# A change to a kernel

A Trainium2 kernel in raw Bass. Each change is traced through the code before it is run; then its result is given, and at the end why.

## The inputs

The reference program's inputs, by name, type and shape:

~~~text
L0_attn_hidden_states: float32 [1, 1024, 256]
L0_attn_ln1_w: float32 [256]
L0_attn_W_in: float32 [256, 770]
L0_attn_conv_w: float32 [4, 512]
L0_attn_conv_b: float32 [512]
L0_attn_dt_bias: float32 [2]
L0_attn_A_log: float32 [2]
L0_attn_D: float32 [2]
L0_attn_norm_w: float32 [256]
L0_attn_W_out: float32 [256, 256]
L0_attn_ln2_w: float32 [256]
L0_attn_w1: float32 [256, 1024]
L0_attn_w3: float32 [256, 1024]
L0_attn_w2: float32 [1024, 256]
L0_ffn_factors: float32 [8, 256, 256]
L0_ffn_bias: float32 [256]
L1_attn_W_Q: float32 [32, 256, 64]
L1_attn_W_K: float32 [8, 256, 64]
L1_attn_W_V: float32 [8, 256, 64]
L1_attn_W_O: float32 [8, 64, 256]
L1_ffn_gate_w: float32 [8, 256]
L1_ffn_w1: float32 [8, 704, 256]
L1_ffn_w3: float32 [8, 704, 256]
L1_ffn_w2: float32 [8, 256, 704]
~~~

## The kernel

This version passes the check below. Parts that the changes do not touch are left out, as marked.

~~~python
from contextlib import ExitStack
import numpy as np
import concourse.bass as bass
from concourse import mybir
F32 = mybir.dt.float32
F32R = mybir.dt.float32r
BF16 = mybir.dt.bfloat16
I32 = mybir.dt.int32
U32 = mybir.dt.uint32
ALU = mybir.AluOpType
ACT = mybir.ActivationFunctionType
AX_X = mybir.AxisListType.X
P = 128
T = 1024
TT = T // P
D = 256
KD = D // P
GT = 4
GROUPS = TT // GT
GW = GT * P
# ... lines 21 to 29 left out
DH = 64
QH = 32 // HEADS
QKV = HEADS * DH
QB = QKV // P
E = 8
I = 704
# ... lines 36 to 48 left out
def build(nc, x_in, small_in, const_in, w_in, w_out, f_w13, f_w2, factors, ffn_bias, wq, wk, wv, wo,
          gate, m_w1, m_w3, m_w2, m_w2t, out):
    slots_in = nc.dram_tensor("expert_in", [SLOT_TILES * P, SLOT_W], F32, kind="Internal").ap()
    with ExitStack() as ctx:
# ... lines 53 to 71 left out
        FAC_AT = -(-KD * N_IN // 8) * 8
        WQ_AT = FAC_AT + RANK * KD * D
        qkv_w = [view(overlay(name, below, 3 * KD * QKV), 0, 3, KD * QKV)
                 for name, below in (("qkv_w_hi", WQ_AT + KD * QKV), ("qkv_w_lo", FAC_AT + KD * D))]
        hT_lo = view(overlay("hT_lo", WQ_AT + QH * KD * QKV + KD * T, KD * T), 0, KD, T)
# ... lines 77 to 81 left out
        at = 0
        win_sb = view(early, at, KD, N_IN); at += FAC_AT
        fac_sb = view(early, at, RANK, KD * D); at += RANK * KD * D
        wq_sb = view(early, at, QH, KD * QKV); at += QH * KD * QKV
        zs = view(early, at, KD, T); kv_at = at; at += KD * T
        yg = view(early, at, KD, T); at += KD * T
        xpad = view(early, at, CONV_BLOCKS, T + TAPS - 1); ffn_a = [view(early, at, FB, GW)]
        at += CONV_BLOCKS * (T + TAPS - 1)
        cv = view(early, at, CONV_BLOCKS, T); ffn_a.append(view(early, at, FB, GW))
        at += CONV_BLOCKS * T
        assert at <= 2 * E * KD * I
        mixed_w = view(early, FAC_AT, KD, D)
        qkv_src = [early[:, c:c + KD * QKV] for c in (WQ_AT, kv_at, kv_at + KD * QKV)]
        ew1 = view(early, 0, E, KD * I)
        ew3 = view(early, E * KD * I, E, KD * I)
        at = 0
        fw13 = mid[:, at:at + 2 * KD * FF].rearrange("p (w k n) -> p w k n", w=2, k=KD); at += 2 * KD * FF
        fw2 = view(mid, at, FB, D); at += FB * D
        wout_sb = view(mid, at, KD, D); at += KD * D
        tok = view(mid, at, 2, 2 * P); at += 4 * P
        ddx = view(mid, at, 2, H_SSD * P); at += 4 * P
        ramp = view(mid, at, 2, H_SSD * P); at += 4 * P
        decays = view(mid, at, 2, 4 * P); at += 8 * P
        mt = view(mid, at, 2, H_SSD * P); at += 4 * P
        ce = view(mid, at, 2, H_SSD * P); at += 4 * P
        sq = view(mid, at, 2, H_SSD * P); at += 4 * P
        state = view(mid, at, 2, H_SSD, P); at += 2 * H_SSD * P
        assert at <= E * IB * D
        qT = view(mid, 0, QB, T)
        v_sb = view(mid, 2 * QB * T, TT, QKV)
# ... lines 112 to 116 left out
        at = 0
        xs = view(work, at, 2, SLOT_W); at += 2 * SLOT_W
        eg = view(work, at, 2, IH); at += I
        ea = view(work, at, 2, I); at += 2 * I
        eaT = view(work, at, 2, IB, P); at += 2 * IB * P
        ey = view(work, at, 2, D); at += 2 * D
        assert at <= 7 * 1024
# ... lines 124 to 136 left out
        mhalf = sb("mhalf", TT)
# ... lines 138 to 145 left out
        psums = sb("psums", TT * HEADS)
# ... lines 147 to 169 left out
        with nc.sbuf_tensor("rows", [P, 2 * TT * D + KD * T + TT * SLOT_W], F32) as rows_t:
# ... lines 171 to 174 left out
            hT = view(hT_t, 0, KD, T)
# ... lines 176 to 181 left out
        split_w = [[view(split_t, (w * 2 + part) * KD * I, KD, I) for part in range(2)] for w in range(2)]
        xsT_t = sb("xsT", 4 * D, F32R)
        xsT = [[view(xsT_t, (2 * part + b) * D, KD, P) for b in range(2)] for part in range(2)]
        ps = ctx.enter_context(nc.psum_tensor("ps", [P, 8, 512], F32))
        s_x = [sem(f"x_loaded{g}") for g in range(GROUPS)]
# ... lines 187 to 194 left out
        s_pool0 = sem("pool_constants")
        s_var, s_rstd, s_hh, s_tr, s_hT = (sem(n) for n in (
            "variance", "rstd", "normalised", "transposed", "feature_major"))
# ... lines 198 to 209 left out
        s_xr = sem("x_plus_residual")
        s_gu, s_sg, s_fa, s_fo, s_x1 = (sem(n) for n in (
            "ffn_gate_up", "ffn_silu", "ffn_act", "ffn_out", "x1"))
        s_fsum, s_wqsum = sem("factors_summed"), sem("wq_summed")
        s_xb, s_mx, s_x2 = sem("x_plus_bias"), sem("mixing"), sem("x2")
# ... lines 215 to 222 left out
        s_slots, s_scat, s_table, s_dest = sem("slots"), sem("scattered"), sem("tile_table"), sem("destinations")
        s_now, s_idle = sem("slot_tails_ready"), sem("pool_waited")
        s_xs = [sem(f"slot_tile_loaded{b}") for b in range(2)]
        s_ext, s_exT, s_eg, s_eu, s_esg, s_ea = (sem(n) for n in (
            "slot_tile_transposed", "slot_tile_T", "expert_gate", "expert_up", "expert_silu", "expert_act"))
        s_eat, s_eaa, s_ead, s_ey, s_eyc = (sem(n) for n in (
            "act_transposed", "act_T_scalar", "act_T_vector", "expert_y", "expert_y_copied"))
        s_eys = sem("expert_y_scattered")
        s_xhi, s_eid = sem("slot_tile_hi"), sem("tile_experts")
        s_hTlo, s_fwhi, s_fwlo = sem("feature_major_lo"), sem("ffn_w_hi"), sem("ffn_w_lo")
        s_pwhi, s_pwlo = sem("qkv_w_hi"), sem("qkv_w_lo")
        s_whi = [sem(f"expert_w{w}_hi") for w in (1, 3)]
        s_wlo = [sem(f"expert_w{w}_lo") for w in (1, 3)]
# ... lines 236 to 241 stand in the diff
        def scalar_fills(q):
            return sum(is_k(i) or i % 2 == 0 for i in range(q + 1))
        def vector_fills(q):
            return sum(is_k(i) or i % 2 == 1 for i in range(q + 1))
        def qv_dst(q):
            g, j = divmod(q, 12)
            if j < 4:
                return qT[:, j, g * GW:(g + 1) * GW], float(DH) ** -0.5
            return v_sb[:, g * GT + j - 8, :], 1.0
        def k_parts(q):
            g, j = divmod(q, 12)
            c = slice(g * GW, (g + 1) * GW)
            for h in range(2):
                half, other = slice(h * DH, (h + 1) * DH), slice((1 - h) * DH, (2 - h) * DH)
                n = 2 * (j - 4) + h
# ... lines 257 to 262 stand in the diff
        @block.sync
        def _(sp):
            xv = x_in.rearrange("(t p) d -> p t d", p=P)
            for g in range(GROUPS):
                sp.dma_start(x[:, g * GT:(g + 1) * GT, :], xv[:, g * GT:(g + 1) * GT, :]).then_inc(s_x[g], 16)
            sp.dma_start(win_sb, w_in.rearrange("(k p) n -> p k n", p=P)).then_inc(s_win, 16)
            sp.dma_start(wout_sb, w_out.rearrange("(k p) n -> p k n", p=P)).then_inc(s_mixw, 16)
            sp.dma_start(fac_sb, factors).then_inc(s_fac, 16)
            sp.dma_start(wq_sb, wq).then_inc(s_wq, 16)
            sp.dma_start(fw13, f_w13).then_inc(s_ffnw, 16)
            sp.dma_start(fw2, f_w2.rearrange("(f p) n -> p f n", p=P)).then_inc(s_ffnw, 16)
            sp.dma_start(bias_sb[:, :], ffn_bias).then_inc(s_gate, 16)
# ... lines 275 to 283 left out
            sp.wait_ge(s_x1, TT)
# ... lines 285 to 328 left out
        def _(pool):
            n_pool = [0]
            def link(ins):
                n_pool[0] += 1
                ins.then_inc(s_pool, 1)
                pool.wait_ge(s_pool, n_pool[0])
            nc.gpsimd.memset(mhalf[:, :], -0.5).then_inc(s_pool0, 1)
            nc.gpsimd.memset(xpad[:, :, 0:TAPS - 1], 0.0).then_inc(s_pool0, 1)
            pool.wait_ge(s_pool0, 2)
            nc.gpsimd.memset(pad[:, 0:D], 0.0)
            nc.gpsimd.memset(pad[:, D + 1:D + 2], -1.0)
            nc.gpsimd.memset(pad[:, D + 2:], 0.0)
            def by_head(a):
                return a.rearrange("p (h l) -> p h l", h=H_SSD)
# ... lines 343 to 349 stand in the diff
                    pool.wait_ge(s_var2, g + 1)
                    nc.gpsimd.tensor_tensor(rstd2[:, c], veps2[:, c], mhalf[:, c],
                                            ALU.pow).then_inc(s_rstd2, 1)
            for g in range(GROUPS):
                rstds(PH_MIX, g)
            pool.wait_ge(s_const, 16)
            nc.gpsimd.tensor_copy(pad[:, D:D + 1], cst[:, C_TOKEN + TT:C_TOKEN + TT + 1]).then_inc(s_pad, 1)
            pool.wait_ge(s_fac, 16)
            for r in range(1, RANK):
                link(nc.gpsimd.tensor_tensor(fac_sb[:, 0], fac_sb[:, 0], fac_sb[:, r], ALU.add))
            nc.gpsimd.tensor_scalar(fac_sb[:, 0], fac_sb[:, 0], float(1.0 / np.sqrt(RANK)), None,
                                    ALU.mult).then_inc(s_fsum, 1)
# ... lines 362 to 383 left out
            nc.gpsimd.tensor_tensor(rstd2[:, :], veps2[:, :], mhalf[:, :], ALU.pow).then_inc(s_yr, 1)
            for g in range(GROUPS):
                rstds(PH_FFN, g)
            for t in range(TT):
                pool.wait_ge(s_r2, t + 1)
                nc.gpsimd.tensor_tensor(x[:, t, :], x[:, t, :], xn[:, t, :], ALU.add).then_inc(s_xr, 1)
            pool.wait_ge(s_wq, 16)
            for r in range(1, QH):
                ins = nc.gpsimd.tensor_tensor(wq_sb[:, 0], wq_sb[:, 0], wq_sb[:, r], ALU.add)
                if r < QH - 1:
                    link(ins)
            ins.then_inc(s_wqsum, 1)
            pool.wait_ge(s_gate, 32)
# ... lines 397 to 405 stand in the diff
                if m >= HEADS // 2:
                    pool.wait_ge(s_sc, 2 * (m - HEADS // 2) + 2)
                for h in range(2):
                    half, other = slice(h * DH, (h + 1) * DH), slice((1 - h) * DH, (2 - h) * DH)
                    nc.gpsimd.tensor_copy(q_split[half, 2 * pair + h, :],
                                          qT[half, pair, i * P:(i + 1) * P]).then_inc(s_qhi, 1)
                pool.wait_ge(s_qhi, 2 * m + 2)
                for h in range(2):
                    half, other = slice(h * DH, (h + 1) * DH), slice((1 - h) * DH, (2 - h) * DH)
                    nc.gpsimd.tensor_tensor(q_split[other, 2 * pair + h, :], qT[half, pair, i * P:(i + 1) * P],
                                            q_split[half, 2 * pair + h, :].bitcast(F32), ALU.subtract).then_inc(s_qs, 1)
                    pool.wait_ge(s_qs, 2 * m + h + 1)
            pool.wait_ge(s_padded, (E + 1) * 16)
            pool.wait_ge(s_rstd, GROUPS * PH_MOE)
# ... lines 420 to 423 left out
            for i in range(TT + 2):
# ... lines 425 to 434 left out
                if 1 <= i <= TT:
                    t = i - 1
                    pool.wait_ge(s_var, GROUPS * PH_MOE + t + 1)
                    nc.gpsimd.tensor_tensor(rstd[:, t:t + 1], veps[:, t:t + 1], mhalf[:, t:t + 1],
                                            ALU.pow).then_inc(s_rstd, 1)
                    pool.wait_ge(s_rstd, GROUPS * PH_MOE + t + 1)
# ... lines 441 to 445 left out
            def return_rows(i, b, first=False):
# ... lines 447 to 450 left out
                nc.gpsimd.tensor_tensor(rstd2[:, 0:1], mhalf[:, 0:1], mhalf[:, 0:1], ALU.mult).then_inc(s_idle, 1)
                nc.gpsimd.indirect_dma_start(
                    out=out, out_offset=bass.IndirectOffsetOnAxis(ap=dest_now[:, b:b + 1], axis=0),
                    in_=ey[:, b], in_offset=None, compute_op=ALU.add).then_inc(s_eys, 16)
            pool.wait_ge(s_out, (TT + 1) * 16)
            return_rows(0, 0, first=True)
            return_rows(1, 1)
            with pool.Fori(1, LAST // 2) as j:
                for b in range(2):
                    return_rows(2 * j + b, b)
            return_rows(LAST, 0)
        @block.scalar
        def _(act):
            n_act = [0]
            def link(ins):
                n_act[0] += 1
# ... lines 467 to 473 stand in the diff
                        last = nc.scalar.copy(dst, ps[:, k, :])
                    else:
                        last = nc.scalar.activation(dst, ps[:, k, :], ACT.Copy,
                                                    scale=small[:, scale_col + k:scale_col + k + 1])
                last.then_inc(s_hT, 1)
# ... lines 479 to 486 stand in the diff
                g, fb = IN_FILLS[q]
                act.wait_ge(s_proj, q + 1)
                bank = ps[:, 2 + q % 4, :]
                if fb < 2:
                    last = nc.scalar.activation(zs[:, fb, g * GW:(g + 1) * GW], bank, ACT.Silu)
                else:
                    c = fb - 2
                    nc.scalar.copy(xpad[:, c, TAPS - 1 + g * GW:TAPS - 1 + (g + 1) * GW], bank)
                    last = nc.scalar.activation(
                        cv[:, c, g * GW:(g + 1) * GW], bank, ACT.Identity,
                        scale=small[:, C_CONVW + 4 * c + 3:C_CONVW + 4 * c + 4],
                        bias=small[:, C_CONVB + c:C_CONVB + c + 1])
# ... lines 499 to 539 left out
            for f in range(FB):
                c = slice(f * P, (f + 1) * P)
                nc.scalar.copy(fw13_split[0][:, :, c], w13[:, :, c]).then_inc(s_fwhi, 1)
            feature_major(PH_FFN, 0, C_LN2)
            for q in range(GROUPS * FB):
                if FB + 2 <= q < FB + 5:
                    if q == FB + 2:
                        act.wait_ge(s_wqsum, 1)
                        act.wait_ge(s_kv, 32)
                        act.wait_ge(s_fsum, 1)
                    nc.scalar.copy(qkv_w[0][:, q - FB - 2, :], qkv_src[q - FB - 2]).then_inc(s_pwhi, 1)
                if q == FB:
                    feature_major(PH_FFN, 1, C_LN2)
                act.wait_ge(s_gu, q + 1)
# ... lines 554 to 563 stand in the diff
                    act.wait_ge(s_qkv, q + 1)
                    for half, hi, hi_other, lo in k_parts(q):
                        nc.scalar.copy(hi, ps[half, 2 + q % 6, :])
                        last = nc.scalar.copy(hi_other, ps[half, 2 + q % 6, :])
                    last.then_inc(s_qa, 1)
                elif q % 2 == 0:
                    act.wait_ge(s_qkv, q + 1)
                    dst, scale = qv_dst(q)
                    nc.scalar.activation(dst, ps[:, 2 + q % 6, :], ACT.Copy, scale=scale).then_inc(s_qa, 1)
            def attend(u):
                i, n = divmod(u, HEADS)
                w = (i + 1) * P
                act.wait_ge(s_max, u + 1)
# ... lines 577 to 579 left out
                nc.scalar.activation(probs[u % 4][:, 0:w], src, ACT.Exp, bias=nmax[:, u:u + 1],
                                     accum_out=psums[:, u:u + 1]).then_inc(s_pr, 1)
# ... lines 582 to 620 left out
            def expert_y(i, b, first=False):
# ... lines 622 to 625 left out
                nc.scalar.activation(ey[:, b], ps[:, 6, 0:D], ACT.Copy, scale=w_now[:, b:b + 1]).then_inc(s_eyc, 1)
# ... lines 627 to 634 left out
            def next_weights(i, first=False):
# ... lines 636 to 643 left out
                nc.scalar.copy(idle_act[:, 0:1], mhalf[:, 0:1])
# ... lines 645 to 649 left out
            nc.scalar.copy(idle_act[:, 1:2], mhalf[:, 0:1])
# ... lines 651 to 673 left out
        def _(dve):
# ... lines 675 to 680 left out
            def variances(ph, src, g):
                for t in range(g * GT, (g + 1) * GT):
                    if ph == PH_FFN:
                        dve.wait_ge(s_r2, t + 1)
                    elif ph == PH_FAC:
                        dve.wait_ge(s_x1, t + 1)
                    elif ph == PH_ATT:
                        dve.wait_ge(s_x2, t + 1)
                    ins = V.bn_stats(stats[:, t, :], src[:, t, :])
                link(ins)
                for t in range(g * GT, (g + 1) * GT):
                    ins = V.bn_aggr(mv[:, t, :], stats[:, t, :])
                link(ins)
                c = slice(g * GT, (g + 1) * GT)
                if ph == PH_FFN:
                    link(V.tensor_tensor(veps2[:, c], mv[:, c, 0], mv[:, c, 0], ALU.mult))
                    V.scalar_tensor_tensor(veps[:, c], mv[:, c, 1], EPS, veps2[:, c], ALU.add,
                                           ALU.add).then_inc(s_var, 1)
# ... lines 699 to 708 stand in the diff
                    else:
                        V.tensor_scalar(hh[:, t, :], src[:, t, :], mv[:, t, 0:1], rstd[:, t:t + 1],
                                        ALU.subtract, ALU.mult).then_inc(s_hh, 1)
            for g in range(GROUPS):
                dve.wait_ge(s_x[g], 16)
                variances(PH_MIX, x, g)
            for g in range(GROUPS):
                c = slice(g * GT, (g + 1) * GT)
                dve.wait_ge(s_rstd, g + 1)
# ... lines 718 to 725 stand in the diff
                    V.tensor_scalar(hh[:, t, :], x[:, t, :], mv[:, t, 0:1], rstd2[:, t:t + 1],
                                    ALU.subtract, ALU.mult).then_inc(s_hh, 1)
            for t in range(TT):
                V.tensor_scalar(xn[:, t, :], x[:, t, :], mv[:, t, 0:1], rstd[:, t:t + 1],
                                ALU.subtract, ALU.mult)
            dve.wait_ge(s_const, 16)
            V.tensor_copy(ident_b[:, :], ident)
            for h in range(H_SSD):
                V.tensor_copy(neg_s[:, h * P:(h + 1) * P], cst[:, C_NEGS:C_NEGS + P])
            V.tensor_copy(neg_a[:, :], cst[:, C_NEGA:C_NEGA + P]).then_inc(s_cbf, 1)
            dve.wait_ge(s_small, 16)
            dve.wait_ge(s_mixw, 16)
            for k in range(KD):
# ... lines 739 to 743 left out
            link(V.tensor_tensor(dts[6], ps[:, 6, 64:64 + TT * H_SSD].rearrange("p (t h) -> p t h", h=H_SSD),
                                 row(C_DTB), ALU.add))
            V.scalar_tensor_tensor(dts_t[:, 48:64], dts_t[:, 96:112], -1.0, dts_t[:, 96:112], ALU.mult,
                                   ALU.min).then_inc(s_dtv, 1)
            def convolve(g):
                dve.wait_ge(s_evac, (g + 1) * CONV_BLOCKS)
                for k in range(TAPS - 1):
                    for c in range(CONV_BLOCKS):
# ... lines 752 to 754 left out
                        V.scalar_tensor_tensor(a, xpad[:, c, k + g * GW:k + (g + 1) * GW],
                                               small[:, C_CONVW + 4 * c + k:C_CONVW + 4 * c + k + 1], a,
                                               ALU.mult, ALU.add).then_inc(s_conv, 1)
            convolve(0)
            dve.wait_ge(s_dta, 1)
            V.tensor_scalar(dts[4], dts[3], 1.0, None, ALU.add).then_inc(s_dtv, 1)
            dve.wait_ge(s_dtv, 2)
            link(V.tensor_scalar(dts[7], dts[4], -1.0, None, ALU.add))
            link(V.tensor_scalar(dts[8], dts[7], 0.0, None, ALU.is_equal))
            link(V.tensor_tensor(dts[7], dts[7], dts[8], ALU.add))
# ... lines 765 to 767 left out
            link(V.tensor_tensor(dts[9], dts[9], dts[8], ALU.add))
            link(V.tensor_tensor(dts[9], dts[9], dts[3], ALU.mult))
            V.scalar_tensor_tensor(dts_t[:, 0:16], dts_t[:, 96:112], 0.0, dts_t[:, 144:160], ALU.max,
                                   ALU.add).then_inc(s_dtv, 1)
# ... lines 772 to 790 left out
            for c in range(TT):
                b = c % 2
                if c < TT - 1:
                    masked(c + 1)
                    dve.wait_ge(s_st, c + 1)
                    for h in range(H_SSD):
                        if c == 0:
                            last = V.tensor_copy(state[:, 1, h], ps[:, 5, h * P:(h + 1) * P])
                        else:
                            dve.wait_ge(s_state, c)
                            last = V.scalar_tensor_tensor(state[:, 1 - b, h], state[:, b, h], dec[:, 1, c, h:h + 1],
                                                          ps[:, 5, h * P:(h + 1) * P], ALU.mult, ALU.add)
                    last.then_inc(s_state, 1)
                dve.wait_ge(s_y, c + 1)
                for h in range(H_SSD):
                    ins = V.scalar_tensor_tensor(
                        yg[:, h, c * P:(c + 1) * P], cv[:, 0, c * P:(c + 1) * P], small[:, C_D + h:C_D + h + 1],
                        ps[:, 3 + b, h * P:(h + 1) * P], ALU.mult, ALU.add)
                link(ins)
                V.tensor_tensor(yg[:, :, c * P:(c + 1) * P], yg[:, :, c * P:(c + 1) * P],
                                zs[:, :, c * P:(c + 1) * P], ALU.mult).then_inc(s_yg, 1)
            dve.wait_ge(s_ss, TT)
            V.tensor_scalar(veps2[:, :], ps[:, 7, 0:TT], 1.0 / D, EPS, ALU.mult, ALU.add).then_inc(s_yv, 1)
            dve.wait_ge(s_yr, 1)
            def mixer_residual(g):
                for t in range(g * GT, (g + 1) * GT):
                    dve.wait_ge(s_mo, t + 1)
# ... lines 818 to 824 stand in the diff
                    if ph == PH_FFN:
                        last = V.scalar_tensor_tensor(hT_lo[:, k, c], ps[:, k, :], small[:, C_LN2 + k:C_LN2 + k + 1],
                                                      hi, ALU.mult, ALU.subtract)
                    else:
                        last = V.tensor_tensor(hT_lo[:, k, c], ps[:, k, :], hi, ALU.subtract)
                last.then_inc(s_hTlo, 1)
            def ffn_w_lo(f):
                dve.wait_ge(s_fwhi, f + 1)
                c = slice(f * P, (f + 1) * P)
                V.tensor_tensor(fw13_split[1][:, :, c], fw13.rearrange("p w k n -> p (w k) n")[:, :, c],
                                fw13_split[0][:, :, c].bitcast(F32), ALU.subtract).then_inc(s_fwlo, 1)
            def qkv_w_lo(j):
                dve.wait_ge(s_pwhi, j + 1)
                V.tensor_tensor(qkv_w[1][:, j, :], qkv_src[j], qkv_w[0][:, j, :].bitcast(F32),
                                ALU.subtract).then_inc(s_pwlo, 1)
            def swiglu(g):
                for f in range(FB):
                    if g == 1 and 3 <= f < 6:
                        qkv_w_lo(f - 3)
                    q = g * FB + f
                    dve.wait_ge(s_sg, q + 1)
                    V.tensor_tensor(ffn_a[g][:, f, :], sgate[q % 2], ps[:, 4 + q % 2, :],
# ... lines 847 to 857 stand in the diff
            normalise(PH_FFN, xn, 0)
            variances(PH_FFN, xn, 1)
            ffn_w_lo(0)
            feature_major_lo(PH_FFN, 0)
            ffn_w_lo(1)
# ... lines 863 to 883 stand in the diff
                    dve.wait_ge(s_qa, scalar_fills(q))
                    for half, hi, hi_other, lo in k_parts(q):
                        last = V.tensor_tensor(lo, ps[half, 2 + q % 6, :], hi.bitcast(F32), ALU.subtract)
                    last.then_inc(s_qd, 1)
                elif q % 2:
                    dve.wait_ge(s_qkv, q + 1)
                    dst, scale = qv_dst(q)
                    V.tensor_scalar(dst, ps[:, 2 + q % 6, :], scale, None, ALU.mult).then_inc(s_qd, 1)
            def row_max(u):
                w = (u // HEADS + 1) * P
                dve.wait_ge(s_sc, u + 1)
                src = ps[:, 2 * (u % 2):2 * (u % 2) + 2, :].rearrange("p a b -> p (a b)")[:, 0:w]
                V.tensor_reduce(nmax[:, u:u + 1], src, AX_X, ALU.max, negate=True).then_inc(s_max, 1)
            def normalised(u):
                w = (u // HEADS + 1) * P
                dve.wait_ge(s_pr, u + 1)
                V.reciprocal(pinv[:, u:u + 1], psums[:, u:u + 1]).then_inc(s_pinv, 1)
# ... lines 901 to 903 left out
            def add_attention(i):
                dve.wait_ge(s_ao, i + 1)
                V.tensor_tensor(x[:, i, :], x[:, i, :], ps[:, 6 + i % 2, 0:D], ALU.add).then_inc(s_x3, 1)
            iota_e = iota[:, 0:E].unsqueeze(1).broadcast_to([P, TOP, E])
            def route_variance(t):
# ... lines 909 to 911 left out
                V.tensor_scalar(veps[:, t:t + 1], mv[:, t, 1:2], EPS, None, ALU.add).then_inc(s_var, 1)
            def route_normalise(t):
                dve.wait_ge(s_rstd, GROUPS * PH_MOE + t + 1)
                V.tensor_scalar(hh[:, t, :], x[:, t, :], mv[:, t, 0:1], rstd[:, t:t + 1],
                                ALU.subtract, ALU.mult).then_inc(s_hh, 1)
# ... lines 917 to 920 left out
            def route_choice(t):
# ... lines 922 to 929 left out
                V.tensor_tensor(chosen[:, t, :], onehot[:, t, 0, :], onehot[:, t, 1, :],
                                ALU.add).then_inc(s_chosen, 1)
                V.tensor_copy(slot_rows[:, t, D:D + 1], cst[:, C_TOKEN + t:C_TOKEN + t + 1])
                V.tensor_copy(slot_rows[:, t, D + 1:D + 2], top_f[:, t, 0:1])
                link(V.tensor_tensor(rs[3][:, t:t + 1], top_v[:, t, 0:1], top_v[:, t, 1:2], ALU.add))
                link(V.reciprocal(rs[4][:, t:t + 1], rs[3][:, t:t + 1]))
                V.tensor_scalar(slot_rows[:, t, D + 2:], top_v[:, t, 0:TOP], rs[4][:, t:t + 1], None, ALU.mult)
            def route_slots(t):
                dve.wait_ge(s_cnt, t + 1)
                before = ps[:, 6 + t % 2, D + E:D + 2 * E]
                totals = ps[:, 6 + t % 2, D + 2 * E:D + 3 * E]
                V.tensor_tensor(rank_e[:, t, :], base_e[:, t, :], before, ALU.add)
                link(V.tensor_tensor(base_e[:, t + 1, :], base_e[:, t, :], totals, ALU.add))
                link(V.tensor_tensor(slot_e[:, t], onehot[:, t],
                                     rank_e[:, t, :].unsqueeze(1).broadcast_to([P, TOP, E]), ALU.mult))
                link(V.tensor_reduce(slot_f[:, t, :], slot_e[:, t], AX_X, ALU.add))
# ... lines 946 to 964 left out
            link(V.scalar_tensor_tensor(rs[9], iota[:, 0:E], -float(T), base_e[:, TT, :], ALU.mult, ALU.add))
            link(V.tensor_tensor(prob_e, rs[9].unsqueeze(2).broadcast_to([P, E, TT]),
                                 rs[8].unsqueeze(1).broadcast_to([P, E, TT]), ALU.is_gt))
            link(V.tensor_reduce(rs[9], prob_e, AX_X, ALU.add))
            link(V.tensor_tensor_scan(rs[8], cst[:, C_ONES:C_ONES + E], rs[9], 0.0, ALU.mult, ALU.add))
            link(V.tensor_tensor(ecmp, iota.unsqueeze(2).broadcast_to([P, 24, E]),
                                 rs[8].unsqueeze(1).broadcast_to([P, 24, E]), ALU.is_ge))
            link(V.tensor_reduce(eid_f, ecmp, AX_X, ALU.add))
            link(V.tensor_tensor(ecmp, ecmp, rs[9].unsqueeze(1).broadcast_to([P, 24, E]), ALU.mult))
            first_tile = bias_sb[:, 192:216]
            link(V.tensor_reduce(first_tile, ecmp, AX_X, ALU.add))
            V.tensor_scalar(eid[:, :], eid_f, float(E - 1), None, ALU.min).then_inc(s_eid, 1)
            link(V.scalar_tensor_tensor(first_tile, eid_f, float(TT), first_tile, ALU.mult, ALU.subtract))
            link(V.tensor_tensor(first_tile, first_tile, iota, ALU.add))
# ... lines 979 to 1001 left out
            def slot_tails(i, b, first=False):
# ... lines 1003 to 1007 left out
                V.tensor_tensor(w_now[:, b:b + 1], w_first[:, now], w_second[:, now], ALU.add).then_inc(s_now, 1)
# ... lines 1009 to 1029 left out
                    weights_lo(i + 2, w, e)
            body(0, 0, first=True)
            body(1, 1, first=True)
            with dve.Fori(1, LAST // 2 - 1) as j:
                for b in range(2):
                    body(2 * j + b, b)
            body(LAST - 2, 0)
            expert_aT(LAST - 1, 1)
            expert_act(LAST, 0)
            slot_tails(LAST - 1, 1)
            expert_aT(LAST, 0)
            slot_tails(LAST, 0)
        @block.tensor
# ... lines 1043 to 1055 stand in the diff
                last.then_inc(s_tr, 1)
            pe.wait_ge(s_ident, 16)
            transposes(PH_MIX, 0)
            transposes(PH_MIX, 1)
            pe.wait_ge(s_const, 16)
            pe.wait_ge(s_win, 16)
            for q, (g, fb) in enumerate(IN_FILLS):
                if q < 2 * CONV_BLOCKS and q % CONV_BLOCKS == 0:
                    pe.wait_ge(s_hT, g + 1)
                if q == CONV_BLOCKS:
                    for t in range(TT):
                        for k in range(KD):
                            last = mm(ps[:, 6, 64 + H_SSD * t:64 + H_SSD * (t + 1)], hT[:, k, t * P:(t + 1) * P],
# ... lines 1069 to 1072 left out
                for k in range(KD):
                    last = mm(ps[:, 2 + q % 4, :], win_sb[:, k, fb * P:(fb + 1) * P],
                              hT[:, k, g * GW:(g + 1) * GW], start=(k == 0), stop=(k == KD - 1))
# ... lines 1076 to 1078 left out
            mm(ps[:, 6, 0:16], gt_m, da, start=True, stop=True)
            mm(ps[:, 6, 16:32], ones, da, start=True, stop=True).then_inc(s_decp, 1)
            def front(c):
                cols = slice(c * P, (c + 1) * P)
# ... lines 1083 to 1085 left out
                if c in (0, GT):
                    pe.wait_ge(s_xbc, (c // GT + 1) * CONV_BLOCKS)
# ... lines 1088 to 1096 left out
                mm(ps[:, 2, 0:2 * P], gt_m, rmp, start=True, stop=False)
                mm(ps[:, 2, 0:2 * P], ident_b[:, :], neg_s[:, :], start=False, stop=True)
                mm(ps[:, 2, 2 * P:4 * P], ones, rmp, start=True, stop=True).then_inc(s_front_seg, 1)
                if c >= 1:
                    pe.wait_ge(s_mt, c)
                mm(ps[:, 1, 0:2 * P], cv[:, 1, cols], cv[:, 2:4, cols], start=True, stop=True).then_inc(s_front_g, 1)
            def back(c):
# ... lines 1104 to 1106 left out
                if c < TT - 1:
                    pe.wait_ge(s_ddx, c + 1)
                    mm(ps[:, 5, 0:2 * P], tok[:, b, P:2 * P], ddx[:, b], start=True, stop=True).then_inc(s_st, 1)
# ... lines 1110 to 1112 left out
                last = mm(ps[:, 3 + b, 0:2 * P], tok[:, b, 0:P], mt[:, b], start=True, stop=(c == 0))
                if c:
                    pe.wait_ge(s_ce, c)
                    for h in range(H_SSD):
                        last = mm(ps[:, 3 + b, h * P:(h + 1) * P], state[:, b, h], ce[:, b, h * P:(h + 1) * P],
                                  start=False, stop=(h == 1))
                last.then_inc(s_y, 1)
            def square_sum(c):
                pe.wait_ge(s_sq, c + 1)
                for h in range(H_SSD):
                    last = mm(ps[:, 7, c:c + 1], sq[:, c % 2, h * P:(h + 1) * P], ones[:, 0:1],
# ... lines 1124 to 1126 left out
            for c in range(TT):
                if c < TT - 1:
                    front(c + 1)
                back(c)
                if c:
                    square_sum(c - 1)
            square_sum(TT - 1)
            pe.wait_ge(s_wn, KD)
            for t in range(TT):
                if t >= 2:
                    pe.wait_ge(s_r2, t - 1)
                for k in range(KD):
                    last = mm(ps[:, 5 + t % 2, 0:D], yg[:, k, t * P:(t + 1) * P], wout_sb[:, k, :],
# ... lines 1140 to 1164 stand in the diff
                    for f in range(FB):
# ... lines 1166 to 1209 stand in the diff
            def scores(u):
                i, n = divmod(u, HEADS)
                half = slice(64 * (n % 2), 64 * (n % 2) + 64)
                if u >= 2:
                    pe.wait_ge(s_pr, u - 1)
                pe.wait_ge(s_qs, 2 * (u // 2) + 2)
                for a in range(i // 4 + 1):
                    w = min((i + 1) * P - a * 512, 512)
                    mm(ps[:, 2 * (u % 2) + a, 0:w], q_split[:, n, :], k_hi[:, n, a * 512:a * 512 + w],
                       start=True, stop=False)
                    mm(ps[:, 2 * (u % 2) + a, 0:w], q_split[half, n, :], k_lo[half, n // 2, a * 512:a * 512 + w],
                       start=False, stop=(a < i // 4))
                c = (i % 4) * P
                mm(ps[:, 2 * (u % 2) + i // 4, c:c + P], ident_b[:, :], neg_a[:, :],
# ... lines 1224 to 1233 left out
            def attended(m):
# ... lines 1235 to 1238 left out
                for j in range(i + 1):
                    for h in range(2):
                        n = 2 * pair + h
                        last = mm(ps[h * DH:(h + 1) * DH, 6 + i % 2, pair * P:(pair + 1) * P],
# ... lines 1243 to 1245 left out
            def attention_out(i):
                pe.wait_ge(s_zT, i + 1)
                for c in range(QB):
                    last = mm(ps[:, 6 + i % 2, 0:D], zT[:, c, :], wo_sb[:, c, :], start=(c == 0), stop=(c == QB - 1))
                last.then_inc(s_ao, 1)
            pe.wait_ge(s_wo, 16)
            def route_transposed(i):
                pe.wait_ge(s_hh, TT * PH_MOE + i + 1)
# ... lines 1254 to 1256 left out
            def route_logits(i):
                pe.wait_ge(s_rTc, i + 1)
                for k in range(KD):
                    last = mm(ps[:, 6 + i % 2, D:D + E], routed_T[:, i % 2, k * P:(k + 1) * P], gate_sb[:, k, :],
                              start=(k == 0), stop=(k == KD - 1))
                last.then_inc(s_lg, 1)
            def route_counts(i):
                pe.wait_ge(s_chosen, i + 1)
                mm(ps[:, 6 + i % 2, D + E:D + 2 * E], lt_m, chosen[:, i, :], start=True, stop=True)
                mm(ps[:, 6 + i % 2, D + 2 * E:D + 3 * E], ones, chosen[:, i, :], start=True, stop=True).then_inc(s_cnt, 1)
# ... lines 1267 to 1287 left out
            def expert_up(i, b):
                pe.wait_ge(s_exT, i + 1)
                for w, done in enumerate((s_eg, s_eu)):
                    pe.wait_ge(s_wlo[w], i + 1)
                    for a in range(2):
                        for k in range(KD):
                            for px, pw in PARTS:
                                last = mm(ps[:, 2 * w + a, 0:IH], xsT[px][b][:, k, :],
                                          split_w[w][pw][:, k, a * IH:(a + 1) * IH],
                                          start=(k == 0 and px == pw), stop=(k == KD - 1 and px == 1))
                    last.then_inc(done, 1)
# ... lines 1299 to 1305 left out
            def expert_down(i, b, first=False):
# ... lines 1307 to 1312 left out
                for c in range(IB):
                    w = min(P, I - c * P)
                    last = mm(ps[:, 6, 0:D], eaT[0:w, b, c, :], we[0:w, c, :], start=(c == 0), stop=(c == IB - 1))
# ... lines 1316 to 1353 left out
def kernel(**inputs):
# ... lines 1355 to 1367 left out
    heads_q = a["L1_attn_W_Q"].reshape(HEADS, QH, KD, P, DH).transpose(3, 1, 2, 0, 4).reshape(P, QH, KD * QKV)
    def heads(w):
        return w.reshape(HEADS, KD, P, DH).transpose(2, 1, 0, 3).reshape(P, KD, QKV)
# ... lines 1371 to 1374 left out
    data = {
# ... lines 1376 to 1387 left out
        "wo": a["L1_attn_W_O"].reshape(QKV, D),
# ... lines 1389 to 1404 left out
~~~

## The check

Each version is built for the chip and then run in the instruction-level simulator with its race detector on. The run must end, and the outputs must be finite and agree with the reference within bounds. A version can fail by a data race, a semaphore race, a deadlock, NaN or inf, wrong values, a read of memory that it has not written, or a refusal by the build. The simulator fills memory that was never written with NaN and refuses most reads of bytes that still belong to an earlier tile. The race detector takes semaphore waits and drains, with what follows from them, as order. Queue order serves between TensorE's matmuls and transposes, except in the row-tile case below; on another engine it does not order a compute instruction's write after an earlier compute instruction's read, whatever the distance. It also counts as data races, when nothing orders them, two engines on one PSUM bank and 32-partition quadrant, reads included; two matmuls from different row tiles of one tiling mode into one bank and quadrant; and two Pool instructions in which different Q7 cores both read or both write the same 16 partitions, the cores being counted from each operand's start partition. A wait on an engine's compute instruction covers its earlier compute instructions. Most reads of SBUF or PSUM bytes last written under another tensor's name are refused, padding included.

## Change 1, to the kernel above

~~~diff
--- before.py
+++ after.py
@@ -236,6 +236,7 @@
         s_out = sem("residual_stored")
         s_dve, s_act, s_pool = sem("vector_chain"), sem("scalar_chain"), sem("pool_chain")
         FILLS = GROUPS * 12
+        W_PARTS = ((0, 0), (1, 0), (0, 1))
         PARTS = ((0, 0), (0, 1), (1, 0))
         def is_k(q):
             return 4 <= q % 12 < 8
@@ -257,6 +258,12 @@
                 yield half, k_hi[half, n, c], k_hi[other, n, c], k_lo[half, j - 4, c]
         block = ctx.enter_context(nc.Block())
         PH_MIX, PH_FFN, PH_FAC, PH_ATT, PH_MOE = range(5)
+        NORMS = [(PH_MIX, 0), (PH_MIX, 1), (PH_FFN, 0), (PH_FFN, 1), (PH_FAC, 0), (PH_ATT, 0), (PH_FAC, 1), (PH_ATT, 1)]
+        def norms_to(ph, g):
+            return NORMS.index((ph, g)) + 1
+        def mixing_bank(t):
+            at = (t % 2) * D
+            return ps[:, 2 + t // 2 if t < GT else (t - GT) // 2, at:at + D]
         IN_FILLS = [(g, fb) for g in range(GROUPS) for fb in range(2, 6)] + [(g, fb) for g in range(GROUPS)
                                                                             for fb in range(2)]
         LAST = TILES_MAX - 1
@@ -343,7 +350,7 @@
             def along(a):
                 return a.unsqueeze(2).broadcast_to([P, H_SSD, P])
             def rstds(ph, g):
-                pool.wait_ge(s_var, GROUPS * ph + g + 1)
+                pool.wait_ge(s_var, norms_to(ph, g))
                 c = slice(g * GT, (g + 1) * GT)
                 nc.gpsimd.tensor_tensor(rstd[:, c], veps[:, c], mhalf[:, c], ALU.pow).then_inc(s_rstd, 1)
                 if ph == PH_MIX:
@@ -397,9 +404,8 @@
             for g in range(GROUPS):
                 rstds(PH_FAC, g)
                 for t in range(g * GT, (g + 1) * GT):
-                    pool.wait_ge(s_hh, TT * PH_FAC + t + 1)
+                    pool.wait_ge(s_hh, GT * (norms_to(PH_FAC, g) - 1) + t % GT + 1)
                     nc.gpsimd.tensor_tensor(x[:, t, :], x[:, t, :], bias_sb[:, :], ALU.add).then_inc(s_xb, 1)
-            for g in range(GROUPS):
                 rstds(PH_ATT, g)
             def split_queries(m):
                 i, pair = divmod(m, HEADS // 2)
@@ -467,7 +473,7 @@
                 ins.then_inc(s_act, 1)
                 act.wait_ge(s_act, n_act[0])
             def feature_major(ph, g, scale_col=None):
-                act.wait_ge(s_tr, GROUPS * ph + g + 1)
+                act.wait_ge(s_tr, norms_to(ph, g))
                 for k in range(KD):
                     dst = (hT_hi if ph in (PH_FFN, PH_ATT) else hT)[:, k, g * GW:(g + 1) * GW]
                     if scale_col is None:
@@ -479,8 +485,9 @@
             act.dma_start(cst[:, 0:P], const_in[:, 0:P]).then_inc(s_ident, 16)
             act.dma_start(small[:, :], small_in).then_inc(s_small, 16)
             act.dma_start(cst[:, P:], const_in[:, P:]).then_inc(s_const, 16)
+            act.wait_ge(s_pool0, 2)
+            nc.scalar.activation(psums[:, 0:1], mhalf[:, 0:1], ACT.Copy)
             act.wait_ge(s_small, 16)
-            act.wait_ge(s_pool0, 2)
             feature_major(PH_MIX, 0, C_LN1)
             feature_major(PH_MIX, 1, C_LN1)
             def projected(q):
@@ -554,10 +561,11 @@
                 if q >= 2:
                     act.wait_ge(s_fa, q - 1)
                 nc.scalar.activation(sgate[q % 2], ps[:, 2 + q % 2, :], ACT.Silu).then_inc(s_sg, 1)
-            for g in range(GROUPS):
-                feature_major(PH_FAC, g)
+            feature_major(PH_FAC, 0)
             feature_major(PH_ATT, 0)
             for q in range(FILLS):
+                if q == 1:
+                    feature_major(PH_FAC, 1)
                 if q == 10:
                     feature_major(PH_ATT, 1)
                 if is_k(q):
@@ -699,10 +707,10 @@
                 else:
                     V.tensor_scalar(veps[:, c], mv[:, c, 1], EPS, None, ALU.add).then_inc(s_var, 1)
             def normalise(ph, src, g):
-                dve.wait_ge(s_rstd, GROUPS * ph + g + 1)
+                dve.wait_ge(s_rstd, norms_to(ph, g))
                 for t in range(g * GT, (g + 1) * GT):
                     if ph > 0:
-                        dve.wait_ge(s_tr, GROUPS * (ph - 1) + g + 1)
+                        dve.wait_ge(s_tr, norms_to(ph - 1, g))
                     if ph == PH_FFN:
                         V.tensor_scalar(hh[:, t, :], src[:, t, :], rstd[:, t:t + 1], None,
                                         ALU.mult).then_inc(s_hh, 1)
@@ -718,8 +726,6 @@
                 link(V.tensor_tensor(veps2[:, c], rstd[:, c], rstd[:, c], ALU.mult))
                 link(V.tensor_tensor(veps2[:, c], veps2[:, c], mv[:, c, 1], ALU.mult))
                 V.tensor_scalar(veps2[:, c], veps2[:, c], EPS, None, ALU.add).then_inc(s_var2, 1)
-            for g in range(GROUPS):
-                c = slice(g * GT, (g + 1) * GT)
                 dve.wait_ge(s_rstd2, g + 1)
                 link(V.tensor_tensor(rstd2[:, c], rstd2[:, c], rstd[:, c], ALU.mult))
                 for t in range(g * GT, (g + 1) * GT):
@@ -818,7 +824,7 @@
                     V.scalar_tensor_tensor(xn[:, t, :], ps[:, 5 + t % 2, 0:D], rstd2[:, t:t + 1], xn[:, t, :],
                                            ALU.mult, ALU.add).then_inc(s_r2, 1)
             def feature_major_lo(ph, g):
-                dve.wait_ge(s_hT, GROUPS * ph + g + 1)
+                dve.wait_ge(s_hT, norms_to(ph, g))
                 c = slice(g * GW, (g + 1) * GW)
                 for k in range(KD):
                     hi = hT_hi[:, k, c].bitcast(F32)
@@ -847,11 +853,16 @@
                                     ALU.mult).then_inc(s_fa, 1)
                     if g == 0 and f + 2 < FB:
                         ffn_w_lo(f + 2)
-            def residual(g, ready, base, done):
-                for t in range(g * GT, (g + 1) * GT):
-                    dve.wait_ge(ready, t + 1)
-                    dve.wait_ge(base, t + 1)
-                    V.tensor_tensor(x[:, t, :], x[:, t, :], ps[:, 6 + t % 2, 0:D], ALU.add).then_inc(done, 1)
+            def ffn_residual(tiles):
+                for t in tiles:
+                    dve.wait_ge(s_fo, t + 1)
+                    dve.wait_ge(s_xr, t + 1)
+                    V.tensor_tensor(x[:, t, :], x[:, t, :], ps[:, 6 + t % 2, 0:D], ALU.add).then_inc(s_x1, 1)
+            def mixing_residual(tiles):
+                for t in tiles:
+                    dve.wait_ge(s_mx, t - t % 2 + 2)
+                    dve.wait_ge(s_xb, t + 1)
+                    V.tensor_tensor(x[:, t, :], x[:, t, :], mixing_bank(t), ALU.add).then_inc(s_x2, 1)
             mixer_residual(0)
             variances(PH_FFN, xn, 0)
             mixer_residual(1)
@@ -863,21 +874,25 @@
             normalise(PH_FFN, xn, 1)
             swiglu(0)
             feature_major_lo(PH_FFN, 1)
-            residual(0, s_fo, s_xr, s_x1)
+            ffn_residual(range(GT))
             variances(PH_FAC, x, 0)
             normalise(PH_FAC, x, 0)
             swiglu(1)
-            residual(1, s_fo, s_xr, s_x1)
+            ffn_residual(range(GT, TT - 2))
+            mixing_residual(range(GT))
+            variances(PH_ATT, x, 0)
+            ffn_residual(range(TT - 2, TT - 1))
+            normalise(PH_ATT, x, 0)
+            ffn_residual(range(TT - 1, TT))
             variances(PH_FAC, x, 1)
+            feature_major_lo(PH_ATT, 0)
             normalise(PH_FAC, x, 1)
-            residual(0, s_mx, s_xb, s_x2)
-            variances(PH_ATT, x, 0)
-            normalise(PH_ATT, x, 0)
-            residual(1, s_mx, s_xb, s_x2)
-            feature_major_lo(PH_ATT, 0)
-            variances(PH_ATT, x, 1)
-            normalise(PH_ATT, x, 1)
             for q in range(FILLS):
+                if q == 5:
+                    mixing_residual(range(GT, TT))
+                    variances(PH_ATT, x, 1)
+                if q == 7:
+                    normalise(PH_ATT, x, 1)
                 if q == 9:
                     feature_major_lo(PH_ATT, 1)
                 if is_k(q):
@@ -1043,13 +1058,14 @@
         def _(pe):
             mm = nc.tensor.matmul
             def transposes(ph, g):
-                if ph or g:
-                    pe.wait_ge(s_hT, GROUPS * ph + g)
-                lo_before = {PH_MIX: 0, PH_FFN: g, PH_FAC: GROUPS, PH_ATT: GROUPS + g}[ph]
+                before = norms_to(ph, g) - 1
+                if before:
+                    pe.wait_ge(s_hT, before)
+                lo_before = sum(p in (PH_FFN, PH_ATT) for p, _ in NORMS[:before])
                 if lo_before:
                     pe.wait_ge(s_hTlo, lo_before)
                 for t in range(g * GT, (g + 1) * GT):
-                    pe.wait_ge(s_hh, TT * ph + t + 1)
+                    pe.wait_ge(s_hh, GT * before + t % GT + 1)
                     for k in range(KD):
                         last = nc.tensor.transpose(ps[:, k, (t % GT) * P:(t % GT + 1) * P],
                                                    hh[:, t, k * P:(k + 1) * P], ident)
@@ -1140,25 +1156,37 @@
                               start=(k == 0), stop=(k == KD - 1))
                 last.then_inc(s_mo, 1)
             transposes(PH_FFN, 0)
+            def mixing(g):
+                pe.wait_ge(s_fsum, 1)
+                pe.wait_ge(s_hT, norms_to(PH_FAC, g))
+                for t in range(g * GT, (g + 1) * GT):
+                    for k in range(KD):
+                        last = mm(mixing_bank(t), hT[:, k, t * P:(t + 1) * P], mixed_w[:, k, :],
+                                  start=(k == 0), stop=(k == KD - 1))
+                    last.then_inc(s_mx, 1)
             pe.wait_ge(s_ffnw, 32)
             pe.wait_ge(s_r2, TT)
             for g in range(GROUPS):
-                pe.wait_ge(s_hTlo, g + 1)
+                pe.wait_ge(s_hT, norms_to(PH_FFN, g))
                 for f in range(FB):
                     q = g * FB + f
                     if q >= 2:
                         pe.wait_ge(s_fa, q - 1)
                     pe.wait_ge(s_fwlo, f + 1)
                     for w in range(2):
-                        for k in range(KD):
-                            for pw, ph in PARTS:
+                        for part, (pw, ph) in enumerate(W_PARTS):
+                            if f == 0 and ph:
+                                pe.wait_ge(s_hTlo, g + 1)
+                            for k in range(KD):
                                 last = mm(ps[:, 2 + 2 * w + q % 2, :],
                                           fw13_split[pw][:, w * KD + k, f * P:(f + 1) * P],
                                           hT_split[ph][:, k, g * GW:(g + 1) * GW],
-                                          start=(k == 0 and ph == pw), stop=(k == KD - 1 and pw == 1))
+                                          start=(part == 0 and k == 0), stop=(part == 2 and k == KD - 1))
                     last.then_inc(s_gu, 1)
                 transposes(*((PH_FFN, 1) if g == 0 else (PH_FAC, 0)))
                 for t in range(g * GT, (g + 1) * GT):
+                    if t == TT - 2:
+                        mixing(0)
                     if t >= 2:
                         pe.wait_ge(s_x1, t - 1)
                     pe.wait_ge(s_fa, (g + 1) * FB)
@@ -1166,44 +1194,41 @@
                         last = mm(ps[:, 6 + t % 2, 0:D], ffn_a[g][:, f, (t % GT) * P:(t % GT + 1) * P],
                                   fw2[:, f, :], start=(f == 0), stop=(f == FB - 1))
                     last.then_inc(s_fo, 1)
-            pe.wait_ge(s_fsum, 1)
-            for t in range(TT):
-                if t == GT:
-                    transposes(PH_FAC, 1)
-                if t % GT == 0:
-                    pe.wait_ge(s_hT, GROUPS * PH_FAC + t // GT + 1)
-                pe.wait_ge(*((s_x1, TT - 1 + t) if t < 2 else (s_x2, t - 1)))
-                for k in range(KD):
-                    last = mm(ps[:, 6 + t % 2, 0:D], hT[:, k, t * P:(t + 1) * P], mixed_w[:, k, :],
-                              start=(k == 0), stop=(k == KD - 1))
-                last.then_inc(s_mx, 1)
             transposes(PH_ATT, 0)
             pe.wait_ge(s_pwlo, 3)
             for q in range(GROUPS * 12):
                 g, j = divmod(q, 12)
+                if q == 1:
+                    transposes(PH_FAC, 1)
+                if q == 4:
+                    mixing(1)
                 if q == 9:
                     transposes(PH_ATT, 1)
                 if j == 0:
-                    pe.wait_ge(s_hTlo, GROUPS + g + 1)
+                    pe.wait_ge(s_hT, norms_to(PH_ATT, g))
+                if q == 0:
+                    pe.wait_ge(s_x2, GT)
                 if q == 4:
-                    pe.wait_ge(s_x2, TT)
+                    pe.wait_ge(s_x1, TT)
                 if q >= 6:
                     if is_k(q - 6) or q % 2:
                         pe.wait_ge(s_qd, vector_fills(q - 6))
                     else:
                         pe.wait_ge(s_qa, scalar_fills(q - 6))
                 bank = ps[:, 2 + q % 6, :]
-                for k in range(KD):
-                    for pw, ph in PARTS:
+                for part, (pw, ph) in enumerate(W_PARTS):
+                    if j == 0 and ph:
+                        pe.wait_ge(s_hTlo, GROUPS + g + 1)
+                    for k in range(KD):
+                        ends = dict(start=(part == 0 and k == 0), stop=(part == 2 and k == KD - 1))
                         if j < 8:
                             at = k * QKV + (j % 4) * P
                             last = mm(bank, qkv_w[pw][:, j // 4, at:at + P], hT_split[ph][:, k, g * GW:(g + 1) * GW],
-                                      start=(k == 0 and ph == pw), stop=(k == KD - 1 and pw == 1))
+                                      **ends)
                         else:
                             t = g * GT + j - 8
                             last = mm(bank, hT_split[ph][:, k, t * P:(t + 1) * P],
-                                      qkv_w[pw][:, 2, k * QKV:(k + 1) * QKV],
-                                      start=(k == 0 and ph == pw), stop=(k == KD - 1 and pw == 1))
+                                      qkv_w[pw][:, 2, k * QKV:(k + 1) * QKV], **ends)
                 last.then_inc(s_qkv, 1)
             pe.wait_ge(s_qa, scalar_fills(FILLS - 1))
             pe.wait_ge(s_qd, vector_fills(FILLS - 1))
~~~

### Trace

1. Hunks in order.
- `W_PARTS`: part order (pw, ph) = (0,0), (1,0), (0,1).
- `NORMS`, `norms_to`, `mixing_bank`: renumber `s_var`, `s_rstd`, `s_tr`, `s_hT`, `s_hh`; mixing output moves to banks 2, 3 (t<4) and 0, 1 (t≥4).
- Pool `rstds`: new wait value; ATT g follows FAC g.
- ScalarE: new Copy into `psums[:, 0:1]`; FAC 1 evacuation moves to q==1.
- VectorE: MIX loops merged; `residual` split in two; group-1 work moves into the q loop.
- PE: `transposes` waits; `mixing(g)`; FFN and QKV part loops; old mixing loop removed with its `s_x1`/`s_x2` waits; `pe.wait_ge(s_x2, TT)` at q==4 replaced by `s_x2>=GT` (q==0) and `s_x1>=TT` (q==4).

2. Numbering. MIX0=1, MIX1=2, FFN0=3, FFN1=4, FAC0=5, ATT0=6, FAC1=7, ATT1=8. VectorE increments `s_var` in the order FAC0, ATT0, FAC1, ATT1; Pool issues `rstds` in that order; PE issues transposes FAC0, ATT0, FAC1 (q==1), ATT1 (q==9); ScalarE follows the same order. `s_hh`: FAC0 gives 17..20, ATT0 21..24, FAC1 25..28, ATT1 29..32. Pool waits `4*(7-1)+t%4+1` = 25..28 for FAC1; PE waits `4*before+t%4+1`, the same ranges. Totals stay 8 and 32, matching `GROUPS * PH_MOE` and `TT * PH_MOE`. `lo_before`: FFN0 0, FFN1 1, FAC0 2, ATT0 2, FAC1 3, ATT1 3; `s_hTlo` rises at FFN0, FFN1, ATT0, ATT1. All consistent.

3. New ScalarE Copy. `mhalf` is written by the first memset, covered by `s_pool0>=2`. `psums[:, 0:1]` is rewritten by `attend(0)` after many waits on later ScalarE increments. SBUF fp32 to SBUF fp32 is legal. Closed by `act.wait_ge(s_pool0, 2)`.

4. Merged MIX loop. Does the group-0 `hh` write need anything from group 1? Pool runs `rstds(MIX,0)`: waits `s_var>=1`, then `s_var2>=1`. Both `variances` precede on VectorE, and `s_var2` rises before `dve.wait_ge(s_rstd2, 1)`. Group 1 repeats on columns 4..7. No cycle.

5. FFN part order. For f==0, part 2 reads `hT_lo` only after `s_hTlo>=g+1`; parts 0 and 1 read `hT_hi` after `s_hT>=norms_to(PH_FFN,g)`. `start` falls on part 0, k 0, and each group completes before the next bank is opened. Banks 2..5 were previously read by the mixer; `s_r2>=TT` still stands before them.

6. `mixing(0)` at t==6. Banks 2, 3 were last read by the Silu for the final q values. PE has already passed `s_fa>=(g+1)*FB` at t=4, and each `s_fa` increment follows `s_sg`, so those reads are done. Tiles 0, 1 share bank 2 (columns 0:256, 256:512), tiles 2, 3 bank 3. The Trainium skill, PSUM — Partial Sum Buffer, states that a first matmul clears written-bits, not data, so tile 0's finished sum survives tile 1's start. Readers wait `s_mx >= t - t%2 + 2`: 2, 2, 4, 4, so no read meets a write in the same bank. QKV q=0, 1 overwrite banks 2, 3 after `s_x2>=4`.

7. Cycle test up to the q loop. PE t=6 needs `s_x1>=5`, t=7 `s_x1>=6`: `ffn_residual(4,5)` precedes `mixing_residual(0..3)`. That needs `s_mx` 4 (issued before t=6) and `s_xb` 1..4 (after `s_hh` 17..20). `transposes(ATT,0)` needs `s_hh` 21..24, after `ffn_residual(6)`, whose `s_fo>=7` is earlier on PE. At q==1, `transposes(FAC,1)` needs `s_hTlo>=3` and `s_hh` 25..28, both reachable. ScalarE at q==1 waits `s_tr>=7`, then gives `s_hT` 7, which `mixing(1)` needs. VectorE handles q=4 (needs `s_qa`, PE q=4) before q==5's residual. PE q=9 needs `s_hh` 29..32 from VectorE q==7, which needs only PE q≤6. No deadlock appears.

8. `mixing(1)` writes banks 0, 1 at q==4. Earlier readers: ScalarE FAC1 evacuation, covered by `s_hT>=7`; VectorE `feature_major_lo(ATT,0)`, covered by `s_hTlo>=3`. Readers wait `s_mx` 6, 6, 8, 8. `transposes(ATT,1)` overwrites banks 0, 1 after `s_hh>=29`, a later VectorE instruction than those reads, so they are covered. Banks 6, 7 at q=4, 5 follow `s_x1>=8`.

9. `x` and `hh` hazards. Pool's bias add on tile t waits the FAC normalise of t; `mixing_residual` waits `s_xb`. `normalise(FAC,1)` overwrites `hh[4..7]` after `s_tr>=norms_to(FFN,1)`=4; `normalise(ATT,1)` after `s_tr>=7`. `rstd[4:8]` for ATT1 is rewritten after `s_var>=8`, later than the FAC1 normalise. `mv` and `stats` rewrites follow waits that descend from `s_xb`, hence from `s_hh`. These close on `s_xb`.

10. Lifetimes that moved: `hT`, `mixed_w`, `ffn_a`, `fw2`. `qT` aliases `fw13` in `mid`. ScalarE writes `qT` at q=0 after `s_qkv>=1`, which follows the last `fw2` matmul on PE and PE's `s_fwlo` waits, hence the reads of `fw13`; covered. `mixed_w` is `early[FAC_AT : FAC_AT+KD*D]`; `qkv_w_lo` starts at `FAC_AT + KD*D`, so it is clear of it. `mixing(1)` reads `hT[:, :, 512:1024]` and `mixed_w` at q==4, before `s_qkv>=5`; the first k writes (q=4) come after that increment. Where `k_hi`, `k_lo` and `q_split` lie is in lines left out.

11. `hT_hi` against `hT`. Now ScalarE writes `hT_hi` group 0 (ATT0) before it writes `hT` group 1 (FAC1), and `mixing(0)` reads `hT` group 0 before `transposes(ATT,0)`, whose `s_tr` 6 gates that write. If the names share storage by group, columns 0:512 and 512:1024 stay disjoint per k. `hT_hi` group 1 (ATT1, q==10) follows `s_tr>=8`, later than `mixing(1)`. FAC1's write follows `s_tr>=7`, later than the FFN group-1 reads. The definition of `hT_hi` is left out.

12. `hT_lo` sits at `WQ_AT + QH*KD*QKV + KD*T`, the `yg` range. `feature_major_lo(ATT,0)` writes group 0 after `s_hT>=6`, behind `s_tr` 6 and so behind the FFN reads. `qkv_src[1..2]` start at `kv_at` with KD*QKV each; their reads end before `s_pwlo>=3`, earlier on VectorE and unchanged in order.

13. Removed `s_x2>=TT` wait on PE. It protected banks 6, 7, which mixing no longer uses. `add_attention` follows `mixing_residual` on VectorE with linked `variances(ATT,1)` between. The q≥6 waits on `s_qa`/`s_qd` are untouched: q=6 waits `scalar_fills(0)`=1 for bank 2, q=7 `vector_fills(1)`=1 for bank 3. PE's `s_xb` is not needed. SP's `wait_ge(s_x1, TT)` keeps its meaning.

14. QKV parts. j==0: part 2 waits `s_hTlo>=3` (g=0), `>=4` (g=1); later j are behind that wait. VectorE q==9 runs `feature_major_lo(ATT,1)` waiting `s_hT>=8` before it serves q=9; ScalarE gives 8 at q==10 after `s_tr` 8, issued by PE before q=9's matmuls. ScalarE's q=8 needs only `s_qkv>=9`. PE q=10 needs `s_qd` for q=4, done. ScalarE and VectorE on banks 0, 1 are ordered by `s_hT`.

15. Weighing. No printed line leaves a race, cycle or miscount open. The riskiest new access is `mixing(1)` writing banks 0, 1 between two transpose rounds; `pe.wait_ge(s_hT, norms_to(PH_FAC, g))` closes it before, and `s_hh>=29` in `transposes(ATT,1)` after. Residual risk lies in left-out overlays. The forecast is a pass.

Verdict before the run: it passes the check (chance of passing: 72 in 100).

### Result

The version passed the check.

## Why change 1 passed

A near version failed with a data race:

~~~text
PsumBankConflict: PSUM bank conflict (core 0): DVE READ(ps) and the earlier PE WRITE(ps) both use PSUM bank 2, partitions 0-31, and nothing orders them: the earlier instruction is PE instruction #435 and engine DVE is only synchronized with PE instructions through #433.
Prior Instruction I-4055 :  PE Matmult out=[dt.float32@ps_set+1280:[[4096, 128], [1, 256]]] in=[dt.float32@early_set+1800:[[22528, 128], [1, 256]], dt.float32@rows_set+5248:[[8224, 128], [1, 128]]] start_tensor_calc=False stop_tensor_calc=True tile_size=(128, 128) tile_position=(0, 0)  update:S[mixing]++1
[cut]
~~~

From that version to this one:

~~~diff
--- before.py
+++ after.py
@@ -861,5 +861,5 @@
             def mixing_residual(tiles):
                 for t in tiles:
-                    dve.wait_ge(s_mx, t + 1)
+                    dve.wait_ge(s_mx, t - t % 2 + 2)
                     dve.wait_ge(s_xb, t + 1)
                     V.tensor_tensor(x[:, t, :], x[:, t, :], mixing_bank(t), ALU.add).then_inc(s_x2, 1)
~~~

The tightest place is `mixing_bank`, which packs two tiles into one PSUM bank. For t = 0 and 1, `2 + t // 2` is bank 2, at columns 0:256 and 256:512. `mixing(g)` raises `s_mx` once per tile, and no wait separates tile 1's matmuls from tile 0's.

The Trainium skill, PSUM — Partial Sum Buffer, gives the rule: two engines on one bank and quadrant collide even at different addresses. The check counts this as a data race.

`dve.wait_ge(s_mx, t - t % 2 + 2)` holds it. The values are 2, 2, 4, 4, 6, 6, 8, 8, so a read starts only after both tiles of its bank are written.

The near version waited for `t + 1`. Tile 0's add then passes at `s_mx` 1 while tile 1 is still written into bank 2. The message fits. I-4055 writes 256 columns from `ps_set+1280`; bank 2 starts at 1024, so this is column 256, tile 1's half. It is the closing matmul, with `update:S[mixing]++1`. VectorE is synchronised through #433 and the write is #435, two matmuls later, one tile's worth. The reader's line is cut, but #433 is tile 0's closing matmul, the one that `s_mx` 1 covers, so the reader is tile 0's add.

The earlier kernel waited for `t + 1` safely because tiles alternated between banks 6 and 7 and TensorE waited on `s_x1` or `s_x2` before it wrote a bank again. Neither version's behaviour on the chip: not run.

The trace in hindsight. Step 6 decided it: "Readers wait `s_mx >= t - t%2 + 2`: 2, 2, 4, 4"; step 8 repeated it for banks 0 and 1.

Step 15 ranked `mixing(1)` writing banks 0, 1 between two transpose rounds as riskiest; the near run points instead at the shared-bank read of steps 6 and 8.

Step 10 (`k_hi`, `k_lo`, `q_split`) and step 11 (`hT_hi`) rested on left-out lines, as did step 12's use of `yg` for `hT_lo` through the unprinted `overlay`. The pass settles those overlay doubts for the simulator's check.

To carry over. When a change packs two matmul outputs into one PSUM bank, check that each VectorE or ScalarE read waits for the count of the last matmul into that bank and quadrant, not only for its own columns, or that TensorE waits for that read before it writes the bank again.
